# A change to a kernel

A Trainium2 kernel in raw Bass. Each change is traced through the code before it is run; then its result is given, and at the end why.

## The inputs

From the reference program:

~~~python
kernel_name = 'mk_dlrm_tower_d1_rec_r8_887ed9'
~~~

The reference program's inputs, by name, type and shape:

~~~text
r_dense_features: float32 [2048, 128]
ids: int32 [2048, 26]
tbl_0: float32 [1250, 128]
tbl_1: float32 [125000, 128]
tbl_2: float32 [12500, 128]
tbl_3: float32 [1000, 128]
tbl_4: float32 [12500, 128]
tbl_5: float32 [12500, 128]
tbl_6: float32 [12500, 128]
tbl_7: float32 [1000, 128]
tbl_8: float32 [1250, 128]
tbl_9: float32 [1000, 128]
tbl_10: float32 [1000, 128]
tbl_11: float32 [1000, 128]
tbl_12: float32 [12500, 128]
tbl_13: float32 [1000, 128]
tbl_14: float32 [1250, 128]
tbl_15: float32 [1000, 128]
tbl_16: float32 [12500, 128]
tbl_17: float32 [1000, 128]
tbl_18: float32 [12500, 128]
tbl_19: float32 [12500, 128]
tbl_20: float32 [1250, 128]
tbl_21: float32 [1000, 128]
tbl_22: float32 [1000, 128]
tbl_23: float32 [12500, 128]
tbl_24: float32 [1000, 128]
tbl_25: float32 [1000, 128]
W_top1: float32 [607, 512]
b_top1: float32 [512]
W_top2: float32 [512, 256]
b_top2: float32 [256]
W_top3: float32 [256, 1]
~~~

## The kernel

This version passes the check below.

~~~python
from contextlib import ExitStack
import concourse.bass as bass
import numpy as np
from concourse import mybir
BATCH, FIELDS, DIM = 2048, 26, 128
FEATURES = FIELDS + 1
SMALL_ROWS = 1000
ONEHOT = [3, 7, 9, 10, 11, 13, 15, 17]
GATHER = [f for f in range(FIELDS) if f not in ONEHOT]
SLOTS = [0] + [1 + f for f in GATHER] + [1 + f for f in ONEHOT]
HALF = 128
BLOCK = 2 * HALF
BLOCKS = BATCH // BLOCK
SHIFTS = FEATURES // 2
PAIR_F = 9
PAIR_CHUNKS = FEATURES // PAIR_F
PAIR_ROWS = PAIR_F * SHIFTS
N1, N2 = 512, 256
def build_tower(nc, dense_t, gather_ids, onehot_ids, tables, small_tables, row_numbers,
                identity, w1_pairs, w1_dense, b1, w2, b2, w3, out):
    f32, f32r, i32 = mybir.dt.float32, mybir.dt.float32r, mybir.dt.int32
    ALU, ACT = mybir.AluOpType, mybir.ActivationFunctionType
    NG, NO = len(GATHER), len(ONEHOT)
    GROUP = 4
    GROUPS = [(s, min(GROUP, NG - s)) for s in range(0, NG, GROUP)]
    NGR = len(GROUPS)
    TCHUNKS = 8
    TPART = SMALL_ROWS // TCHUNKS
    PAIRS = NO // 2
    QUADS, QROWS = 4, 32
    BANK_ROWS = QROWS // 2
    WRAP = FEATURES + SHIFTS
    TB = BLOCK // QUADS
    PITCH = WRAP * TB
    XCHUNKS = PAIR_CHUNKS + 1
    K1, K2 = N1 // 128, N2 // 128
    scratch = nc.dram_tensor("interaction_scratch", (128, PITCH), f32, kind="Internal").ap()
    ctx = ExitStack()
    with ctx:
        def sb(name, shape, dt=f32):
            return ctx.enter_context(nc.sbuf_tensor(name, shape, dt))
        def sem(name):
            return ctx.enter_context(nc.semaphore(name))
        ident = sb("ident", [128, 128])
        rownum = sb("rownum", [TPART, TCHUNKS])
        idx = [sb(f"idx{h}", [128, NG], i32) for h in range(2)]
        oh_ids = sb("oh_ids", [TPART, NO, BLOCK], i32)
        rows = [sb(f"rows{h}", [128, NG, DIM]) for h in range(2)]
        EW = HALF * FEATURES
        emb = [sb(f"emb{h}", [128, EW + 32 - FEATURES]) for h in range(2)]
        stage = [sb(f"stage{s}", [128, 1024]) for s in range(2)]
        tbl = [sb(f"tbl_{p}", [TPART, NO, TCHUNKS, DIM], f32r) for p in ("hi", "lo")]
        onehot = [sb(f"onehot{s}", [TPART, TCHUNKS, BLOCK], f32r) for s in range(2)]
        dense = sb("dense", [128, BLOCK])
        inter = sb("inter", [128, WRAP, TB])
        x = sb("x", [128, XCHUNKS, BLOCK])
        xr = [sb(f"x_{p}", [128, XCHUNKS, BLOCK], f32r) for p in ("hi", "lo")]
        w1r = [sb(f"w1_{p}", [128, XCHUNKS, N1], f32r) for p in ("hi", "lo")]
        w2r = [sb(f"w2_{p}", [128, K1, N2], f32r) for p in ("hi", "lo")]
        w3s = sb("w3s", [128, K2])
        b1s = sb("b1s", [128, K1])
        b2s = sb("b2s", [128, K2])
        h1 = sb("h1", [128, K1, BLOCK])
        h1r = [sb(f"h1_{p}", [128, K1, BLOCK], f32r) for p in ("hi", "lo")]
        h2 = sb("h2", [128, K2, BLOCK])
        ycol = sb("ycol", [128, 2 * BLOCKS])
        yrow = sb("yrow", [2 * BLOCKS, 128])
        def pb(name):
            return ctx.enter_context(nc.psum_tensor(name, [128, 512], f32))
        ps_t = [pb(f"ps_t{b}") for b in range(2)]
        ps_o = [pb(f"ps_o{b}") for b in range(2)]
        ps_g = [pb(f"ps_g{b}") for b in range(2)]
        ps_m = [pb(f"ps_m{b}") for b in range(2)]
        consts_loaded = sem("consts_loaded")
        stage_loaded = [sem(f"stage_loaded{s}") for s in range(2)]
        idx_loaded = [sem(f"idx_loaded{h}") for h in range(2)]
        oh_ids_loaded = sem("oh_ids_loaded")
        dense_loaded = sem("dense_loaded")
        gathered = [[sem(f"gathered{h}_{g}") for g in range(NGR)] for h in range(2)]
        stage_split = sem("stage_split")
        onehot_ready = sem("onehot_ready")
        onehot_used = sem("onehot_used")
        onehot_placed = sem("onehot_placed")
        dense_placed = sem("dense_placed")
        transposed = sem("transposed")
        rows_placed = sem("rows_placed")
        gram_done = sem("gram_done")
        gram_copied = sem("gram_copied")
        inter_stored = sem("inter_stored")
        x_loaded = [sem(f"x_loaded{c}") for c in range(XCHUNKS)]
        staged = sem("staged")
        x_hi = sem("x_hi")
        h1_hi = sem("h1_hi")
        x_split = sem("x_split")
        l1_done = sem("l1_done")
        h1_ready = sem("h1_ready")
        h1_split = sem("h1_split")
        l2_done = sem("l2_done")
        h2_ready = sem("h2_ready")
        l3_done = sem("l3_done")
        y_copied = sem("y_copied")
        y_turned = sem("y_turned")
        y_row = sem("y_row")
        pool_step, sp_step, dve_step = sem("pool_step"), sem("sp_step"), sem("dve_step")
        out_stored = sem("out_stored")
        def wait(eng, s, value):
            if not isinstance(value, int) or value > 0:
                eng.wait_ge(s, value)
        items = [(small_tables[k].rearrange("(p c) d -> p (c d)", c=TCHUNKS), TPART, TCHUNKS * DIM)
                 for k in range(NO)]
        items += [(w1_pairs[:, 0:2, :].rearrange("p c n -> p (c n)"), PAIR_ROWS, 2 * N1),
                  (w1_pairs[:, 2, :], PAIR_ROWS, N1),
                  (w1_dense.rearrange("p c n -> p (c n)"), 128, 2 * N1),
                  (w2.rearrange("p c n -> p (c n)"), 128, K1 * N2)]
        block = ctx.enter_context(nc.Block())
        @block.sync
        def _(sp):
            def load_idx(i, h):
                sp.dma_start(idx[h][:, :], gather_ids[2 * i + h]).then_inc(idx_loaded[h], 16)
            def load_oh_ids(i):
                src = onehot_ids[i]
                sp.dma_start(oh_ids[:, :, :].rearrange("p k b -> p (k b)"),
                             src.to_broadcast([TPART, NO * BLOCK])).then_inc(oh_ids_loaded, 16)
            def load_dense(i):
                sp.dma_start(dense[:, :], dense_t[i]).then_inc(dense_loaded, 16)
            def load_stage(n):
                src, r, w = items[n]
                if n >= 2:
                    sp.wait_ge(stage_split, n - 1)
                sp.dma_start(stage[n % 2][0:r, 0:w], src).then_inc(stage_loaded[n % 2], 16)
            def next_block_loads(i):
                sp.wait_ge(transposed, 2 * NGR * i + NGR)
                sp.sem_inc(sp_step, 1)
                load_idx(i + 1, 0)
                sp.wait_ge(onehot_ready, NO * (i + 1))
                sp.sem_inc(sp_step, 1)
                load_oh_ids(i + 1)
                sp.wait_ge(dense_placed, 2 * (i + 1))
                sp.sem_inc(sp_step, 1)
                load_dense(i + 1)
                sp.wait_ge(transposed, 2 * NGR * i + 2 * NGR)
                sp.sem_inc(sp_step, 1)
                load_idx(i + 1, 1)
            def turn_interactions(i):
                sp.wait_ge(gram_copied, 8 * (i + 1))
                sp.sem_inc(sp_step, 1)
                wait(sp, x_split, XCHUNKS * i)
                sp.dma_start(scratch, inter[:, :, :].rearrange("p g t -> p (g t)")
                             ).then_inc(inter_stored, 16)
                sp.dma_start(x[:, PAIR_CHUNKS, :], dense_t[i]).then_inc(x_loaded[PAIR_CHUNKS], 16)
                sp.wait_ge(inter_stored, 16 * (i + 1))
                for c in range(PAIR_CHUNKS):
                    for j in range(QUADS):
                        src = bass.AP(tensor=scratch.tensor,
                                      offset=(QROWS * j + PAIR_F * c) * PITCH + (PAIR_F * c + 1) * TB,
                                      ap=[[PITCH + TB, PAIR_F], [TB, SHIFTS], [1, TB]])
                        sp.dma_start(x[0:PAIR_ROWS, c, TB * j:TB * (j + 1)], src
                                     ).then_inc(x_loaded[c], 16)
            load_idx(0, 0)
            load_idx(0, 1)
            sp.dma_start(rownum[:, :], row_numbers).then_inc(consts_loaded, 16)
            load_oh_ids(0)
            load_stage(0)
            load_stage(1)
            load_dense(0)
            for dst, src in ((ident, identity), (w3s, w3), (b1s, b1), (b2s, b2)):
                sp.dma_start(dst[:, :], src).then_inc(consts_loaded, 16)
            for n in range(2, len(items)):
                load_stage(n)
            next_block_loads(0)
            turn_interactions(0)
            with sp.Fori(1, BLOCKS - 1) as i:
                next_block_loads(i)
                turn_interactions(i)
            turn_interactions(BLOCKS - 1)
            sp.wait_ge(y_row, 1)
            sp.dma_start(out, yrow[:, :]).then_inc(out_stored, 16)
            sp.wait_ge(out_stored, 16)
        @block.gpsimd
        def _(pool):
            def gather_half(i, h):
                pool.wait_ge(idx_loaded[h], 16 * (i + 1))
                for g, (s, n) in enumerate(GROUPS):
                    wait(pool, transposed, 2 * NGR * (i - 1) + NGR * h + g + 1)
                    pool.sem_inc(pool_step, 1)
                    for k in range(s, s + n):
                        pool.indirect_dma_start(
                            rows[h][:, k, :], None, tables[k],
                            bass.IndirectOffsetOnAxis(ap=idx[h][:, k:k + 1], axis=0),
                        ).then_inc(gathered[h][g], 16)
            gather_half(0, 0)
            gather_half(0, 1)
            with pool.Fori(1, BLOCKS) as i:
                gather_half(i, 0)
                gather_half(i, 1)
        @block.tensor
        def _(pe):
            def onehot_lookups(i, pairs):
                for u in pairs:
                    for k in (2 * u, 2 * u + 1):
                        if isinstance(i, int):
                            pe.wait_ge(stage_split, k + 1)
                        pe.wait_ge(onehot_ready, NO * i + k + 1)
                        if k % 2 == 0:
                            wait(pe, onehot_placed, 2 * (PAIRS * i + u - 1))
                        o = ps_o[u % 2][:, BLOCK * (k % 2):BLOCK * (k % 2 + 1)]
                        for c in range(TCHUNKS):
                            for p in range(2):
                                mm = pe.matmul(o, tbl[p][:, k, c, :], onehot[k % 2][:, c, :],
                                               start=(c + p == 0), stop=(c == TCHUNKS - 1 and p == 1))
                        mm.then_inc(onehot_used, 1)
            def transposes(i, h):
                for g, (s, n) in enumerate(GROUPS):
                    q = NGR * h + g
                    pe.wait_ge(gathered[h][g], 16 * n * (i + 1))
                    wait(pe, rows_placed, 2 * NGR * i + q - 1)
                    for k in range(n):
                        mm = pe.transpose(ps_t[q % 2][:, 128 * k:128 * (k + 1)], rows[h][:, s + k, :],
                                          ident[:, :])
                    mm.then_inc(transposed, 1)
            def grams(i, h, q):
                if q == 0:
                    pe.wait_ge(rows_placed, 2 * NGR * i + NGR * (h + 1))
                    pe.wait_ge(onehot_placed, NO * (i + 1))
                    pe.wait_ge(dense_placed, 2 * (i + 1))
                wait(pe, gram_copied, 2 * (4 * i + 2 * h + q - 1))
                for u in range(BANK_ROWS):
                    for j in range(QUADS):
                        a = (QROWS * j + BANK_ROWS * q + u) * FEATURES
                        mm = pe.matmul(
                            ps_g[q][QROWS * j:QROWS * (j + 1), FEATURES * u:FEATURES * (u + 1)],
                            emb[h][:, a:a + QROWS], emb[h][:, a:a + FEATURES],
                            start=True, stop=True, tile_position=(0, QROWS * j))
                mm.then_inc(gram_done, 1)
            def split_products(o, w, v, chunks, n):
                terms = [(c, a, b) for c in chunks for a, b in ((0, 0), (0, 1), (1, 0))]
                for m, (c, a, b) in enumerate(terms):
                    r = PAIR_ROWS if w is w1r and c < PAIR_CHUNKS else 128
                    mm = pe.matmul(o, w[a][0:r, c, 128 * n:128 * (n + 1)], v[b][0:r, c, :],
                                   start=(m == 0), stop=(m == len(terms) - 1))
                return mm
            def layer1(m, columns):
                if 0 in columns:
                    pe.wait_ge(x_split, XCHUNKS * (m + 1))
                for n in columns:
                    if n == 0:
                        wait(pe, h2_ready, K2 * m)
                    if n == 2:
                        wait(pe, y_copied, m)
                    o = ps_m[n // 2][:, BLOCK * (n % 2):BLOCK * (n % 2 + 1)]
                    split_products(o, w1r, xr, range(XCHUNKS), n).then_inc(l1_done, 1)
            def layer2(m):
                pe.wait_ge(h1_split, 2 * (m + 1))
                for n in range(K2):
                    o = ps_m[0][:, BLOCK * n:BLOCK * (n + 1)]
                    split_products(o, w2r, h1r, range(K1), n).then_inc(l2_done, 1)
            def layer3(m):
                pe.wait_ge(h2_ready, K2 * (m + 1))
                for t in range(2):
                    for c in range(K2):
                        mm = pe.matmul(ps_m[1][:, t:t + 1], h2[:, c, 128 * t:128 * (t + 1)],
                                       w3s[:, c:c + 1], start=(c == 0), stop=(c == K2 - 1))
                mm.then_inc(l3_done, 1)
            def body(i, first=False, last=False):
                transposes(i, 0)
                onehot_lookups(i, range(PAIRS))
                grams(i, 0, 0)
                if not first:
                    layer1(i - 1, (0, 1))
                grams(i, 0, 1)
                if not first:
                    layer1(i - 1, (2, 3))
                if last:
                    layer2(i - 1)
                    layer3(i - 1)
                transposes(i, 1)
                grams(i, 1, 0)
                if not first and not last:
                    layer2(i - 1)
                grams(i, 1, 1)
                if not first and not last:
                    layer3(i - 1)
            pe.wait_ge(consts_loaded, 16 * 5)
            body(0, first=True)
            pe.wait_ge(stage_split, len(items))
            with pe.Fori(1, BLOCKS - 1) as i:
                body(i)
            body(BLOCKS - 1, last=True)
            layer1(BLOCKS - 1, range(K1))
            layer2(BLOCKS - 1)
            layer3(BLOCKS - 1)
            pe.wait_ge(y_copied, BLOCKS)
            pe.transpose(ps_t[0][0:2 * BLOCKS, 0:128], ycol[:, :], ident[:, :]).then_inc(y_turned, 1)
        @block.scalar
        def _(act):
            def emb_view(h):
                return emb[h][:, 0:EW].rearrange("d (r f) -> d r f", f=FEATURES)
            def place_onehot(i, pairs):
                for u in pairs:
                    if u == 0:
                        wait(act, gram_done, 4 * i)
                    act.wait_ge(onehot_used, NO * i + 2 * u + 2)
                    f = 1 + NG + 2 * u
                    for h in range(2):
                        for k in range(2):
                            src = ps_o[u % 2][:, BLOCK * k:BLOCK * (k + 1)].rearrange(
                                "d (j h t) -> d j h t", h=2, t=QROWS)[:, :, h, :]
                            dst = emb_view(h)[:, :, f + k].rearrange("d (j t) -> d j t", t=QROWS)
                            op = nc.scalar.activation(dst, src, ACT.Copy)
                        op.then_inc(onehot_placed, 1)
            def place_rows(i, h):
                wait(act, gram_done, 4 * (i - 1) + 2 * (h + 1))
                for g, (s, n) in enumerate(GROUPS):
                    q = NGR * h + g
                    act.wait_ge(transposed, 2 * NGR * i + q + 1)
                    src = ps_t[q % 2][:, 0:128 * n].rearrange("d (k r) -> d r k", r=128)
                    nc.scalar.activation(emb_view(h)[:, :, 1 + s:1 + s + n], src, ACT.Copy
                                         ).then_inc(rows_placed, 1)
            def copy_grams(i, h, q):
                if h == 0 and q == 0:
                    wait(act, inter_stored, 16 * i)
                act.wait_ge(gram_done, 4 * i + 2 * h + q + 1)
                src = ps_g[q][:, 0:BANK_ROWS * FEATURES].rearrange("p (t g) -> p g t", g=FEATURES)
                t = QROWS * h + BANK_ROWS * q
                nc.scalar.activation(inter[:, 0:FEATURES, t:t + BANK_ROWS], src, ACT.Copy
                                     ).then_inc(gram_copied, 1)
                nc.scalar.activation(inter[:, FEATURES:WRAP, t:t + BANK_ROWS], src[:, 0:SHIFTS, :],
                                     ACT.Copy).then_inc(gram_copied, 1)
            def relu1(m, columns):
                if 0 in columns:
                    wait(act, h1_split, 2 * m)
                for n in columns:
                    if n % 2 == 0:
                        act.wait_ge(l1_done, K1 * m + n + 2)
                    nc.scalar.activation(h1[:, n, :], ps_m[n // 2][:, BLOCK * (n % 2):BLOCK * (n % 2 + 1)],
                                         ACT.Relu, bias=b1s[:, n:n + 1]).then_inc(h1_ready, 1)
            def relu2(m):
                wait(act, l3_done, m)
                act.wait_ge(l2_done, K2 * (m + 1))
                for n in range(K2):
                    nc.scalar.activation(h2[:, n, :], ps_m[0][:, BLOCK * n:BLOCK * (n + 1)],
                                         ACT.Relu, bias=b2s[:, n:n + 1]).then_inc(h2_ready, 1)
            def body(i, first=False, last=False):
                place_rows(i, 0)
                place_onehot(i, range(PAIRS))
                copy_grams(i, 0, 0)
                if not first:
                    relu1(i - 1, (0, 1))
                copy_grams(i, 0, 1)
                if not first:
                    relu1(i - 1, (2, 3))
                if last:
                    relu2(i - 1)
                place_rows(i, 1)
                copy_grams(i, 1, 0)
                if not first and not last:
                    relu2(i - 1)
                copy_grams(i, 1, 1)
            act.wait_ge(consts_loaded, 16 * 5)
            body(0, first=True)
            with act.Fori(1, BLOCKS - 1) as i:
                body(i)
            body(BLOCKS - 1, last=True)
            relu1(BLOCKS - 1, range(K1))
            relu2(BLOCKS - 1)
        @block.vector
        def _(dve):
            count = [0]
            def in_order(op):
                op.then_inc(staged, 1)
                count[0] += 1
                dve.wait_ge(staged, count[0])
            def split_stage(n):
                src, r, w = items[n]
                dve.wait_ge(stage_loaded[n % 2], 16 * (n // 2 + 1))
                s = stage[n % 2]
                if n < NO:
                    parts = [t[:, n, :, :].rearrange("p c d -> p (c d)") for t in tbl]
                elif n == NO:
                    parts = [t[0:r, 0:2, :].rearrange("p c n -> p (c n)") for t in w1r]
                elif n == NO + 1:
                    parts = [t[0:r, 2, :] for t in w1r]
                elif n == NO + 2:
                    in_order(nc.vector.tensor_tensor(s[:, 0:N1], s[:, 0:N1], s[:, N1:2 * N1], ALU.add))
                    parts, w = [t[:, PAIR_CHUNKS, :] for t in w1r], N1
                else:
                    parts = [t[:, :, :].rearrange("p c n -> p (c n)") for t in w2r]
                hi, lo = parts
                in_order(nc.vector.tensor_copy(hi, s[0:r, 0:w]))
                nc.vector.tensor_tensor(lo, s[0:r, 0:w], hi.bitcast(f32), ALU.subtract
                                        ).then_inc(stage_split, 1)
            def make_onehot(i, k):
                if k == 0:
                    dve.wait_ge(oh_ids_loaded, 16 * (i + 1))
                wait(dve, onehot_used, NO * i + k - 1)
                for c in range(TCHUNKS):
                    op = nc.vector.tensor_scalar(onehot[k % 2][:, c, :], oh_ids[:, k, :],
                                                 rownum[:, c:c + 1], None, ALU.is_equal)
                op.then_inc(onehot_ready, 1)
            def place_dense(i):
                dve.wait_ge(dense_loaded, 16 * (i + 1))
                wait(dve, gram_done, 4 * i)
                for h in range(2):
                    src = dense[:, :].rearrange("d (j h t) -> d j h t", h=2, t=QROWS)[:, :, h, :]
                    dst = emb[h][:, 0:EW].rearrange("d (j t f) -> d j t f", t=QROWS, f=FEATURES)
                    nc.vector.tensor_copy(dst[:, :, :, 0], src).then_inc(dense_placed, 1)
            def split_x(m):
                wait(dve, l1_done, K1 * m)
                for c in (PAIR_CHUNKS, *range(PAIR_CHUNKS)):
                    r, n = (128, 1) if c == PAIR_CHUNKS else (PAIR_ROWS, QUADS)
                    dve.wait_ge(x_loaded[c], 16 * n * (m + 1))
                    nc.vector.tensor_copy(xr[0][0:r, c, :], x[0:r, c, :]).then_inc(x_hi, 1)
                    dve.wait_ge(x_hi, XCHUNKS * m + (c + 1) % XCHUNKS + 1)
                    nc.vector.tensor_tensor(xr[1][0:r, c, :], x[0:r, c, :],
                                            xr[0][0:r, c, :].bitcast(f32), ALU.subtract
                                            ).then_inc(x_split, 1)
            def split_h1(m):
                wait(dve, l2_done, K2 * m)
                for a in range(2):
                    dve.wait_ge(h1_ready, K1 * m + 2 * a + 2)
                    part = [t[:, 2 * a:2 * a + 2, :].rearrange("p c b -> p (c b)") for t in (h1, *h1r)]
                    nc.vector.tensor_copy(part[1], part[0]).then_inc(h1_hi, 1)
                    dve.wait_ge(h1_hi, 2 * m + a + 1)
                    nc.vector.tensor_tensor(part[2], part[0], part[1].bitcast(f32), ALU.subtract
                                            ).then_inc(h1_split, 1)
            def copy_y(m):
                dve.wait_ge(l3_done, m + 1)
                dve.sem_inc(dve_step, 1)
                nc.vector.tensor_copy(ycol[:, bass.ds(2 * m, 2)], ps_m[1][:, 0:2]
                                      ).then_inc(y_copied, 1)
            dve.wait_ge(consts_loaded, 16 * 5)
            for h in range(2):
                nc.vector.memset(emb[h][:, EW:], 0.0)
            for k in range(NO):
                split_stage(k)
                make_onehot(0, k)
            for n in range(NO, len(items)):
                split_stage(n)
            place_dense(0)
            for k in range(2):
                make_onehot(1, k)
            def body(i, last=False):
                for k in range(2, NO):
                    make_onehot(i, k)
                place_dense(i)
                split_x(i - 1)
                split_h1(i - 1)
                if not last:
                    for k in range(2):
                        make_onehot(i + 1, k)
                copy_y(i - 1)
            with dve.Fori(1, BLOCKS - 1) as i:
                body(i)
            body(BLOCKS - 1, last=True)
            split_x(BLOCKS - 1)
            split_h1(BLOCKS - 1)
            copy_y(BLOCKS - 1)
            dve.wait_ge(y_turned, 1)
            nc.vector.tensor_copy(yrow[:, :], ps_t[0][0:2 * BLOCKS, 0:128]).then_inc(y_row, 1)
def kernel(**inputs):
    import concourse.bacc as bacc
    from concourse.bass_utils import run_bass_kernel_spmd
    a = {k: np.asarray(v) for k, v in inputs.items()}
    ids = a["ids"].reshape(BLOCKS, 4, 2, 32, FIELDS)
    gather_ids = ids[..., GATHER].transpose(0, 2, 1, 3, 4).reshape(2 * BLOCKS, HALF, len(GATHER))
    onehot_ids = a["ids"].reshape(BLOCKS, BLOCK, FIELDS)[..., ONEHOT].transpose(0, 2, 1)
    dense_t = a["r_dense_features"].reshape(BLOCKS, BLOCK, DIM).transpose(0, 2, 1)
    w1 = a["W_top1"]
    row_of, n = {}, DIM
    for f in range(FEATURES):
        for g in range(f + 1, FEATURES):
            row_of[f, g] = n
            n += 1
    order = [row_of[tuple(sorted((SLOTS[f], SLOTS[(f + k) % FEATURES])))]
             for f in range(FEATURES) for k in range(1, SHIFTS + 1)]
    w1_pairs = w1[order].reshape(PAIR_CHUNKS, PAIR_ROWS, N1).transpose(1, 0, 2)
    w1_dense = np.stack([w1[:DIM], w1[n:]], axis=1)
    named = {
        "dense_t": dense_t,
        "gather_ids": gather_ids,
        "onehot_ids": onehot_ids.reshape(BLOCKS, 1, len(ONEHOT) * BLOCK),
        "tables": [a[f"tbl_{f}"] for f in GATHER],
        "small_tables": [a[f"tbl_{f}"] for f in ONEHOT],
        "row_numbers": np.arange(SMALL_ROWS, dtype=np.float32).reshape(SMALL_ROWS // 8, 8),
        "identity": np.eye(128, dtype=np.float32),
        "w1_pairs": w1_pairs,
        "w1_dense": w1_dense,
        "b1": a["b_top1"].reshape(N1 // 128, 128).T,
        "w2": a["W_top2"].reshape(N1 // 128, 128, N2).transpose(1, 0, 2),
        "b2": a["b_top2"].reshape(N2 // 128, 128).T,
        "w3": a["W_top3"].reshape(N2 // 128, 128).T,
    }
    nc = bacc.Bacc("TRN2", target_bir_lowering=False, num_devices=1)
    arrays = {}
    def declare(name, array):
        array = np.ascontiguousarray(array)
        arrays[name] = array
        return nc.dram_tensor(name, array.shape, mybir.dt.from_np(array.dtype), kind="ExternalInput").ap()
    args = {}
    for name, v in named.items():
        args[name] = ([declare(f"{name}_{n}", t) for n, t in enumerate(v)] if isinstance(v, list)
                      else declare(name, v))
    args["out"] = nc.dram_tensor("out", (2 * BLOCKS, HALF), mybir.dt.float32, kind="ExternalOutput").ap()
    build_tower(nc, **args)
    result = run_bass_kernel_spmd(nc, [arrays], core_ids=[0])
    return result.results[0]["out"].reshape(BATCH, 1)
~~~

## The check

Each version is built for the chip and then run in the instruction-level simulator with its race detector on. The run must end, and the outputs must be finite and agree with the reference within bounds. A version can fail by a data race, a semaphore race, a deadlock, NaN or inf, wrong values, a read of memory that it has not written, or a refusal by the build. The simulator fills memory that was never written with NaN and refuses most reads of bytes that still belong to an earlier tile.

## Change 1, to the kernel above

~~~diff
--- before.py
+++ after.py
@@ -88,7 +88,8 @@
         gram_copied = sem("gram_copied")
         inter_stored = sem("inter_stored")
         x_loaded = [sem(f"x_loaded{c}") for c in range(XCHUNKS)]
-        staged = sem("staged")
+        stage_hi = sem("stage_hi")
+        w1_dense_added = sem("w1_dense_added")
         x_hi = sem("x_hi")
         h1_hi = sem("h1_hi")
         x_split = sem("x_split")
@@ -112,6 +113,19 @@
                   (w1_pairs[:, 2, :], PAIR_ROWS, N1),
                   (w1_dense.rearrange("p c n -> p (c n)"), 128, 2 * N1),
                   (w2.rearrange("p c n -> p (c n)"), 128, K1 * N2)]
+        DENSE_ITEM = NO + 2
+        def split_of(n):
+            if n < NO:
+                parts = [t[:, n, :, :].rearrange("p c d -> p (c d)") for t in tbl]
+            elif n == NO:
+                parts = [t[0:PAIR_ROWS, 0:2, :].rearrange("p c n -> p (c n)") for t in w1r]
+            elif n == NO + 1:
+                parts = [t[0:PAIR_ROWS, 2, :] for t in w1r]
+            elif n == DENSE_ITEM:
+                parts = [t[:, PAIR_CHUNKS, :] for t in w1r]
+            else:
+                parts = [t[:, :, :].rearrange("p c n -> p (c n)") for t in w2r]
+            return (N1 if n in (NO + 1, DENSE_ITEM) else 1024, *parts)
         block = ctx.enter_context(nc.Block())
         @block.sync
         def _(sp):
@@ -195,29 +209,28 @@
                 gather_half(i, 1)
         @block.tensor
         def _(pe):
-            def onehot_lookups(i, pairs):
-                for u in pairs:
-                    for k in (2 * u, 2 * u + 1):
-                        if isinstance(i, int):
-                            pe.wait_ge(stage_split, k + 1)
-                        pe.wait_ge(onehot_ready, NO * i + k + 1)
-                        if k % 2 == 0:
-                            wait(pe, onehot_placed, 2 * (PAIRS * i + u - 1))
-                        o = ps_o[u % 2][:, BLOCK * (k % 2):BLOCK * (k % 2 + 1)]
-                        for c in range(TCHUNKS):
-                            for p in range(2):
-                                mm = pe.matmul(o, tbl[p][:, k, c, :], onehot[k % 2][:, c, :],
-                                               start=(c + p == 0), stop=(c == TCHUNKS - 1 and p == 1))
-                        mm.then_inc(onehot_used, 1)
-            def transposes(i, h):
-                for g, (s, n) in enumerate(GROUPS):
-                    q = NGR * h + g
-                    pe.wait_ge(gathered[h][g], 16 * n * (i + 1))
-                    wait(pe, rows_placed, 2 * NGR * i + q - 1)
-                    for k in range(n):
-                        mm = pe.transpose(ps_t[q % 2][:, 128 * k:128 * (k + 1)], rows[h][:, s + k, :],
-                                          ident[:, :])
-                    mm.then_inc(transposed, 1)
+            def onehot_lookups(i, u):
+                for k in (2 * u, 2 * u + 1):
+                    if isinstance(i, int):
+                        pe.wait_ge(stage_split, k + 1)
+                    pe.wait_ge(onehot_ready, NO * i + k + 1)
+                    if k % 2 == 0:
+                        wait(pe, onehot_placed, 2 * (PAIRS * i + u - 1))
+                    o = ps_o[u % 2][:, BLOCK * (k % 2):BLOCK * (k % 2 + 1)]
+                    for c in range(TCHUNKS):
+                        for p in range(2):
+                            mm = pe.matmul(o, tbl[p][:, k, c, :], onehot[k % 2][:, c, :],
+                                           start=(c + p == 0), stop=(c == TCHUNKS - 1 and p == 1))
+                    mm.then_inc(onehot_used, 1)
+            def transposes(i, h, g):
+                s, n = GROUPS[g]
+                q = NGR * h + g
+                pe.wait_ge(gathered[h][g], 16 * n * (i + 1))
+                wait(pe, rows_placed, 2 * NGR * i + q - 1)
+                for k in range(n):
+                    mm = pe.transpose(ps_t[q % 2][:, 128 * k:128 * (k + 1)], rows[h][:, s + k, :],
+                                      ident[:, :])
+                mm.then_inc(transposed, 1)
             def grams(i, h, q):
                 if q == 0:
                     pe.wait_ge(rows_placed, 2 * NGR * i + NGR * (h + 1))
@@ -239,21 +252,19 @@
                     mm = pe.matmul(o, w[a][0:r, c, 128 * n:128 * (n + 1)], v[b][0:r, c, :],
                                    start=(m == 0), stop=(m == len(terms) - 1))
                 return mm
-            def layer1(m, columns):
-                if 0 in columns:
+            def layer1(m, n):
+                if n == 0:
                     pe.wait_ge(x_split, XCHUNKS * (m + 1))
-                for n in columns:
-                    if n == 0:
-                        wait(pe, h2_ready, K2 * m)
-                    if n == 2:
-                        wait(pe, y_copied, m)
-                    o = ps_m[n // 2][:, BLOCK * (n % 2):BLOCK * (n % 2 + 1)]
-                    split_products(o, w1r, xr, range(XCHUNKS), n).then_inc(l1_done, 1)
-            def layer2(m):
-                pe.wait_ge(h1_split, 2 * (m + 1))
-                for n in range(K2):
-                    o = ps_m[0][:, BLOCK * n:BLOCK * (n + 1)]
-                    split_products(o, w2r, h1r, range(K1), n).then_inc(l2_done, 1)
+                    wait(pe, h2_ready, K2 * m)
+                if n == 2:
+                    wait(pe, y_copied, m)
+                o = ps_m[n // 2][:, BLOCK * (n % 2):BLOCK * (n % 2 + 1)]
+                split_products(o, w1r, xr, range(XCHUNKS), n).then_inc(l1_done, 1)
+            def layer2(m, n):
+                if n == 0:
+                    pe.wait_ge(h1_split, 2 * (m + 1))
+                o = ps_m[0][:, BLOCK * n:BLOCK * (n + 1)]
+                split_products(o, w2r, h1r, range(K1), n).then_inc(l2_done, 1)
             def layer3(m):
                 pe.wait_ge(h2_ready, K2 * (m + 1))
                 for t in range(2):
@@ -262,60 +273,90 @@
                                        w3s[:, c:c + 1], start=(c == 0), stop=(c == K2 - 1))
                 mm.then_inc(l3_done, 1)
             def body(i, first=False, last=False):
-                transposes(i, 0)
-                onehot_lookups(i, range(PAIRS))
+                for u in range(PAIRS):
+                    transposes(i, 0, u)
+                    onehot_lookups(i, u)
+                for g in range(PAIRS, NGR):
+                    transposes(i, 0, g)
+                if first:
+                    grams(i, 0, 0)
+                    transposes(i, 1, 0)
+                    transposes(i, 1, 1)
+                    grams(i, 0, 1)
+                    for g in range(2, NGR):
+                        transposes(i, 1, g)
+                    grams(i, 1, 0)
+                    grams(i, 1, 1)
+                    return
+                layer1(i - 1, 0)
                 grams(i, 0, 0)
-                if not first:
-                    layer1(i - 1, (0, 1))
+                layer1(i - 1, 1)
+                transposes(i, 1, 0)
+                layer1(i - 1, 2)
+                transposes(i, 1, 1)
                 grams(i, 0, 1)
-                if not first:
-                    layer1(i - 1, (2, 3))
+                layer1(i - 1, 3)
+                transposes(i, 1, 2)
                 if last:
-                    layer2(i - 1)
+                    layer2(i - 1, 0)
+                    layer2(i - 1, 1)
+                    transposes(i, 1, 3)
                     layer3(i - 1)
-                transposes(i, 1)
+                    for g in range(4, NGR):
+                        transposes(i, 1, g)
+                    grams(i, 1, 0)
+                    grams(i, 1, 1)
+                    return
+                for g in range(3, NGR):
+                    transposes(i, 1, g)
+                layer2(i - 1, 0)
                 grams(i, 1, 0)
-                if not first and not last:
-                    layer2(i - 1)
+                layer2(i - 1, 1)
                 grams(i, 1, 1)
-                if not first and not last:
-                    layer3(i - 1)
+                layer3(i - 1)
             pe.wait_ge(consts_loaded, 16 * 5)
             body(0, first=True)
             pe.wait_ge(stage_split, len(items))
             with pe.Fori(1, BLOCKS - 1) as i:
                 body(i)
             body(BLOCKS - 1, last=True)
-            layer1(BLOCKS - 1, range(K1))
-            layer2(BLOCKS - 1)
+            for n in range(K1):
+                layer1(BLOCKS - 1, n)
+            for n in range(K2):
+                layer2(BLOCKS - 1, n)
             layer3(BLOCKS - 1)
             pe.wait_ge(y_copied, BLOCKS)
             pe.transpose(ps_t[0][0:2 * BLOCKS, 0:128], ycol[:, :], ident[:, :]).then_inc(y_turned, 1)
         @block.scalar
         def _(act):
+            def split_hi(n):
+                w, hi, lo = split_of(n)
+                if n == DENSE_ITEM:
+                    act.wait_ge(w1_dense_added, 1)
+                act.wait_ge(stage_loaded[n % 2], 16 * (n // 2 + 1))
+                nc.scalar.activation(hi, stage[n % 2][0:items[n][1], 0:w], ACT.Copy
+                                     ).then_inc(stage_hi, 1)
             def emb_view(h):
                 return emb[h][:, 0:EW].rearrange("d (r f) -> d r f", f=FEATURES)
-            def place_onehot(i, pairs):
-                for u in pairs:
-                    if u == 0:
-                        wait(act, gram_done, 4 * i)
-                    act.wait_ge(onehot_used, NO * i + 2 * u + 2)
-                    f = 1 + NG + 2 * u
-                    for h in range(2):
-                        for k in range(2):
-                            src = ps_o[u % 2][:, BLOCK * k:BLOCK * (k + 1)].rearrange(
-                                "d (j h t) -> d j h t", h=2, t=QROWS)[:, :, h, :]
-                            dst = emb_view(h)[:, :, f + k].rearrange("d (j t) -> d j t", t=QROWS)
-                            op = nc.scalar.activation(dst, src, ACT.Copy)
-                        op.then_inc(onehot_placed, 1)
-            def place_rows(i, h):
-                wait(act, gram_done, 4 * (i - 1) + 2 * (h + 1))
-                for g, (s, n) in enumerate(GROUPS):
-                    q = NGR * h + g
-                    act.wait_ge(transposed, 2 * NGR * i + q + 1)
-                    src = ps_t[q % 2][:, 0:128 * n].rearrange("d (k r) -> d r k", r=128)
-                    nc.scalar.activation(emb_view(h)[:, :, 1 + s:1 + s + n], src, ACT.Copy
-                                         ).then_inc(rows_placed, 1)
+            def place_onehot(i, u):
+                if u == 0:
+                    wait(act, gram_done, 4 * i)
+                act.wait_ge(onehot_used, NO * i + 2 * u + 2)
+                f = 1 + NG + 2 * u
+                for h in range(2):
+                    src = ps_o[u % 2][:, :].rearrange("d (k j h t) -> d k j h t", k=2, h=2, t=QROWS
+                                                      )[:, :, :, h, :]
+                    dst = emb_view(h)[:, :, f:f + 2].rearrange("d (j t) k -> d k j t", t=QROWS)
+                    nc.scalar.activation(dst, src, ACT.Copy).then_inc(onehot_placed, 1)
+            def place_rows(i, h, g):
+                if g == 0:
+                    wait(act, gram_done, 4 * (i - 1) + 2 * (h + 1))
+                s, n = GROUPS[g]
+                q = NGR * h + g
+                act.wait_ge(transposed, 2 * NGR * i + q + 1)
+                src = ps_t[q % 2][:, 0:128 * n].rearrange("d (k r) -> d r k", r=128)
+                nc.scalar.activation(emb_view(h)[:, :, 1 + s:1 + s + n], src, ACT.Copy
+                                     ).then_inc(rows_placed, 1)
             def copy_grams(i, h, q):
                 if h == 0 and q == 0:
                     wait(act, inter_stored, 16 * i)
@@ -326,13 +367,12 @@
                                      ).then_inc(gram_copied, 1)
                 nc.scalar.activation(inter[:, FEATURES:WRAP, t:t + BANK_ROWS], src[:, 0:SHIFTS, :],
                                      ACT.Copy).then_inc(gram_copied, 1)
-            def relu1(m, columns):
-                if 0 in columns:
+            def relu1(m, bank):
+                if bank == 0:
                     wait(act, h1_split, 2 * m)
-                for n in columns:
-                    if n % 2 == 0:
-                        act.wait_ge(l1_done, K1 * m + n + 2)
-                    nc.scalar.activation(h1[:, n, :], ps_m[n // 2][:, BLOCK * (n % 2):BLOCK * (n % 2 + 1)],
+                act.wait_ge(l1_done, K1 * m + 2 * bank + 2)
+                for n in (2 * bank, 2 * bank + 1):
+                    nc.scalar.activation(h1[:, n, :], ps_m[bank][:, BLOCK * (n % 2):BLOCK * (n % 2 + 1)],
                                          ACT.Relu, bias=b1s[:, n:n + 1]).then_inc(h1_ready, 1)
             def relu2(m):
                 wait(act, l3_done, m)
@@ -341,52 +381,57 @@
                     nc.scalar.activation(h2[:, n, :], ps_m[0][:, BLOCK * n:BLOCK * (n + 1)],
                                          ACT.Relu, bias=b2s[:, n:n + 1]).then_inc(h2_ready, 1)
             def body(i, first=False, last=False):
-                place_rows(i, 0)
-                place_onehot(i, range(PAIRS))
+                if first:
+                    split_hi(0)
+                    split_hi(1)
+                for u in range(PAIRS):
+                    place_rows(i, 0, u)
+                    if first and u + 1 < PAIRS:
+                        split_hi(2 * u + 2)
+                        split_hi(2 * u + 3)
+                    place_onehot(i, u)
+                for g in range(PAIRS, NGR):
+                    place_rows(i, 0, g)
                 copy_grams(i, 0, 0)
+                place_rows(i, 1, 0)
                 if not first:
-                    relu1(i - 1, (0, 1))
+                    relu1(i - 1, 0)
+                place_rows(i, 1, 1)
                 copy_grams(i, 0, 1)
+                place_rows(i, 1, 2)
                 if not first:
-                    relu1(i - 1, (2, 3))
+                    relu1(i - 1, 1)
+                place_rows(i, 1, 3)
                 if last:
                     relu2(i - 1)
-                place_rows(i, 1)
+                for g in range(4, NGR):
+                    place_rows(i, 1, g)
                 copy_grams(i, 1, 0)
                 if not first and not last:
                     relu2(i - 1)
                 copy_grams(i, 1, 1)
+                if first:
+                    for n in range(NO, len(items)):
+                        split_hi(n)
             act.wait_ge(consts_loaded, 16 * 5)
             body(0, first=True)
             with act.Fori(1, BLOCKS - 1) as i:
                 body(i)
             body(BLOCKS - 1, last=True)
-            relu1(BLOCKS - 1, range(K1))
+            relu1(BLOCKS - 1, 0)
+            relu1(BLOCKS - 1, 1)
             relu2(BLOCKS - 1)
         @block.vector
         def _(dve):
-            count = [0]
-            def in_order(op):
-                op.then_inc(staged, 1)
-                count[0] += 1
-                dve.wait_ge(staged, count[0])
-            def split_stage(n):
-                src, r, w = items[n]
-                dve.wait_ge(stage_loaded[n % 2], 16 * (n // 2 + 1))
+            def split_lo(n):
+                r = items[n][1]
+                w, hi, lo = split_of(n)
                 s = stage[n % 2]
-                if n < NO:
-                    parts = [t[:, n, :, :].rearrange("p c d -> p (c d)") for t in tbl]
-                elif n == NO:
-                    parts = [t[0:r, 0:2, :].rearrange("p c n -> p (c n)") for t in w1r]
-                elif n == NO + 1:
-                    parts = [t[0:r, 2, :] for t in w1r]
-                elif n == NO + 2:
-                    in_order(nc.vector.tensor_tensor(s[:, 0:N1], s[:, 0:N1], s[:, N1:2 * N1], ALU.add))
-                    parts, w = [t[:, PAIR_CHUNKS, :] for t in w1r], N1
-                else:
-                    parts = [t[:, :, :].rearrange("p c n -> p (c n)") for t in w2r]
-                hi, lo = parts
-                in_order(nc.vector.tensor_copy(hi, s[0:r, 0:w]))
+                if n == DENSE_ITEM:
+                    dve.wait_ge(stage_loaded[n % 2], 16 * (n // 2 + 1))
+                    nc.vector.tensor_tensor(s[:, 0:N1], s[:, 0:N1], s[:, N1:2 * N1], ALU.add
+                                            ).then_inc(w1_dense_added, 1)
+                dve.wait_ge(stage_hi, n + 1)
                 nc.vector.tensor_tensor(lo, s[0:r, 0:w], hi.bitcast(f32), ALU.subtract
                                         ).then_inc(stage_split, 1)
             def make_onehot(i, k):
@@ -432,10 +477,10 @@
             for h in range(2):
                 nc.vector.memset(emb[h][:, EW:], 0.0)
             for k in range(NO):
-                split_stage(k)
+                split_lo(k)
                 make_onehot(0, k)
             for n in range(NO, len(items)):
-                split_stage(n)
+                split_lo(n)
             place_dense(0)
             for k in range(2):
                 make_onehot(1, k)
~~~

### Trace

1. The diff, hunk by hunk.
- Semaphores: `staged` goes, `stage_hi` and `w1_dense_added` come.
- `split_of(n)` returns the width and the hi and lo destinations in `tbl`, `w1r`, `w2r`.
- PE helpers: `onehot_lookups`, `transposes`, `layer1`, `layer2` now take one pair, group or column. Banks are `ps_o`, `ps_t`, `ps_m`.
- PE `body`: transposes of both halves are interleaved with lookups, layer 1 and grams.
- ACT: new `split_hi(n)` writes hi parts from `stage`; `place_onehot` does one activation per half; `place_rows` and `relu1` are split.
- ACT `body`: interleaved; `split_hi(0..7)` sits among the lookups of the first body and `split_hi(8..11)` at its end.
- DVE: `split_lo(n)` replaces `split_stage(n)`, with the same place in the program.

2. Constants. There are 18 gathered fields, so `GROUPS` has sizes 4, 4, 4, 4, 2 and `NGR` is 5. `NO` is 8, `PAIRS` 4, and `items` has 12 entries, so `DENSE_ITEM` is 10. Widths in `split_of`: 1024 for items 0 to 8 and 11, 512 for 9 and 10. These match `TCHUNKS * DIM` = 1024, `2 * N1`, `N1`, and `K1 * N2` = 1024. The row counts still come from `items[n][1]`: 125, 117, 128.

3. Is the order hi, then lo, then reload kept for `stage`? ACT waits `stage_loaded[n % 2]` for 16*(n//2+1), then writes hi and increments `stage_hi`. DVE waits `dve.wait_ge(stage_hi, n + 1)`, reads stage and hi, and increments `stage_split`. SP reloads the slot on `sp.wait_ge(stage_split, n - 1)`, that is after item n-2 is complete on both engines. DVE has no load wait of its own for items other than 10, but `stage_hi` carries it. For item 10, DVE waits for 16*6 on slot 0, adds, and ACT waits `w1_dense_added`. The removed `in_order` waits covered add-to-copy and copy-to-subtract, and both now have a cross-engine wait. The buffer order is sound.

4. Operands of `split_hi`: an SBUF fp32 input and an SBUF f32r output in an ACT Copy. ScalarE reads and writes SBUF, and the DVE form wrote the same dtype there. The merged `place_onehot` view is partition plus k, j, t = 2, 4, 32 on both sides: source strides 256, 64, 1; destination strides 1, 864, 27. That is 256 elements per side, inside one bank, with dim 0 still the partitions. `ps_o` was written by two lookups, and the wait for 8i+2u+2 covers both.

5. First body, lookup part. ACT runs `split_hi(0)`, `split_hi(1)`, then `place_rows(0,0,0)`. DVE reaches `split_lo(0)` with `stage_hi` = 1, then `make_onehot(0,0)`, then item 1. PE does `transposes(0,0,0)` and the lookups of k = 0, 1. ACT then does `split_hi(2)` and `split_hi(3)`; SP loads them after `stage_split` reaches 1 and 2. For u = 2, PE wants `onehot_placed` ≥ 2, given by `place_onehot(0,0)`; for u = 3 it wants 4. `transposes(0,0,g)` wants `rows_placed` ≥ g-1, and ACT has placed g-1 groups by then. `make_onehot(0,7)` wants `onehot_used` ≥ 6, reached by PE's u = 2 pair. This part runs through, ending with `stage_hi` = 8, `stage_split` = 8 and `rows_placed` = 5.

6. What does DVE do next? The unchanged lines are `for n in range(NO, len(items)):` with `split_lo(n)` in it, followed by `place_dense(0)`. So `split_lo(8)` comes next and blocks on `stage_hi` ≥ 9. `place_dense(0)` is the first instruction that increments `dense_placed`, and DVE reaches it only after `split_lo(8)` through `split_lo(11)`.

7. Who raises `stage_hi` to 9? Only `split_hi(8)`. In ACT's body it stands under the last `if first:`, after `copy_grams(i, 1, 1)`. Between step 5's point and there, ACT issues `copy_grams(0,0,0)`, whose wait is `act.wait_ge(gram_done, 4 * i + 2 * h + q + 1)`, that is `gram_done` ≥ 1. ACT's instruction queue is strict FIFO per the Trainium skill's tensor-engine page, so `split_hi(8)` cannot pass it.

8. Who raises `gram_done` to 1? PE's `grams(0, 0, 0)`. With q = 0 it waits for `rows_placed` ≥ 5 (met), `onehot_placed` ≥ 8 (met) and `pe.wait_ge(dense_placed, 2 * (i + 1))`, that is ≥ 2. At that moment `dense_placed` is 0. No other engine increments it.

9. The cycle closes: PE waits for `dense_placed` 2 from DVE; DVE waits for `stage_hi` 9 from ACT; ACT waits for `gram_done` 1 from PE. In the old kernel DVE made the hi copies itself, so `split_stage(8..11)` depended only on the loads and `place_dense(0)` was always reached. Could other work break it? SP has loaded items 8 and 9 and stops at `stage_split` ≥ 9 for item 10, which DVE would give. Pool raises only `gathered` and `pool_step`. Neither touches the three semaphores. The cycle holds on every schedule, in straight code before any loop.

10. Remaining places, briefly. In the steady body, PE `transposes(i,1,2)` wants `rows_placed` 10i+6, given by `place_rows(i,1,0)`, which ACT issues before `relu1(i-1, 0)`. `layer2(i-1, 0)` wants both `h1_split`, fed by `relu1(i-1, 1)`, which ACT issues after `place_rows(i,1,2)`; PE has issued that transpose earlier. In the last body `layer3` wants `relu2`, issued after `place_rows(i,1,3)`, and `transposes(i,1,3)` precedes `layer3`. No second cycle appears there. `ps_m[0]` is rewritten by `layer2` only after `h1_split`, hence after `relu1` read it.

11. Weighing. The stage hand-over, the views and the later interleaving show no fault. The one fault is the three-engine cycle of steps 6 to 9, certain and met in block 0 after the lookups. No race or wrong value is found ahead of it. The forecast is that the version does not end.

Verdict before the run: it deadlocks (chance of passing: 2 in 100).

### Result

The version deadlocked.

~~~text
DeadlockException: Deadlock detected!
simulate(): machine quiescent with 59 timeline(s) still parked — deadlock:
  core 0 I-2261: parked on SemWait { wait: SyncWait { sync_type: semaphore, id: 124, ant_name: Some("gram_done"), wait_mode: sem_ge_imm, wait_value: Some(1), wait_reg: None }, receive_overhead_ns: 8 }
  core 0 I-2576: parked on SemWait { wait: SyncWait { sync_type: semaphore, id: 131, ant_name: Some("stage_hi"), wait_mode: sem_ge_imm, wait_value: Some(9), wait_reg: None }, receive_overhead_ns: 7 }
[cut]
~~~

## Trying a fix

Steps 6 to 9 found this cycle. The message shows its ACT side, `gram_done` ≥ 1, and its DVE side, `stage_hi` ≥ 9; PE's `dense_placed` ≥ 2 is likely among the cut lines. `place_dense(0)` needs no split, so moving it ahead keeps ACT's new order.

~~~diff
--- before.py
+++ after.py
@@ -480,7 +480,7 @@
                 split_lo(k)
                 make_onehot(0, k)
+            place_dense(0)
             for n in range(NO, len(items)):
                 split_lo(n)
-            place_dense(0)
             for k in range(2):
                 make_onehot(1, k)
~~~

`load_dense(0)` does not depend on any split, so `dense_placed` reaches 2 before DVE waits for `stage_hi` 9. PE and ACT can finish block 0, and ACT then runs `split_hi(8)` to `split_hi(11)`; PE's wait for `stage_split` 12 follows its first body. The earlier copies write only column 0 of `emb`, which ACT does not write. The main risk is a fault in the interleaved steady loop, which the deadlock hid; the counts there appear to close. Chance of passing: 90 in 100.

The patched version passed the check.

The run confirms that moving `place_dense(0)` alone breaks the ring; the patched version was not run on a chip. It cures the fault and keeps the whole change. What stays is that items 8 to 11 are split only after ACT's last gram copy of block 0, and SP's `next_block_loads(0)` waits behind the splits of items 8 and 9, because `load_stage(11)` needs `stage_split` ≥ 10. Issuing `split_hi(8..11)` before `copy_grams(0, 0, 0)` is another place to mend.

## Why change 1 failed

The deciding rule comes from the code: each engine's stream stops at an unmet wait, and here every release lies behind another engine's wait. In the original, DVE made the hi copies itself, so after the lookups `place_dense(0)` needed nothing more from ACT. A chip would hang too, since no increment outside the ring reaches these semaphores.

The trace in hindsight. The real cause was reached, and steps 6 to 9 decided it. The message confirms two of the three waits; PE's wait rests on the code. The first result left open the later interleaving judged in step 10; the patched version keeps that interleaving and ran to the end, so the check found no second fault there.

To carry over. When part of one engine's work moves to a second engine, list what the first engine does after its new wait, and check that the second engine's release does not stand behind a wait that those later instructions feed, directly or through other engines.
